# A change to a kernel

A Trainium2 kernel in raw Bass. Each change is traced through the code before it is run; then its result is given, and at the end why.

## The inputs

The reference program's inputs, by name, type and shape:

~~~text
x: float32 [64, 256, 256]
ctx_1024: float32 [64, 77, 256]
mask_BxSxS2_ik0: int32 [64, 256, 77]
g_xattn: float32 [1]
g_ffn: float32 [1]
L0_xattn_W: float32 [256, 256]
L0_xattn_b: float32 [256]
L0_ffn_weight: float32 [256, 256]
~~~

## The kernel

This version passes the check below. Lines that stand in the diff are not repeated here, as marked.

~~~python
from contextlib import ExitStack
import concourse.bass as bass
from concourse import mybir
F32 = mybir.dt.float32
F32R = mybir.dt.float32r
I32 = mybir.dt.int32
ALU = mybir.AluOpType
ACT = mybir.ActivationFunctionType
AX = mybir.AxisListType
P = 128
B = 32
N = 8
R = 4
AHEAD = 5
EPS = 1e-5
ROOT = 16.0
NEG = -1e9
DMA = 16
def flamingo_block(nc: bass.Bass, x: bass.AP, ctx: bass.AP, mask: bass.AP, g_xattn: bass.AP,
                   g_ffn: bass.AP, w_q: bass.AP, b_q: bass.AP, w_ffn: bass.AP, out: bass.AP):
    NB, S, D = x.shape
    K = ctx.shape[1]
    T = S // P
    C = D // P
    assert ROOT * ROOT == D and T == 2 and C == 2 and K <= P and NB % N == 0 and 2 * C * K <= 512 and T * D <= 512
    x_rows = x.rearrange("b (p j) d -> b p j d", j=T)
    out_rows = out.rearrange("b (p j) d -> b p j d", j=T)
    mask_pairs = mask.rearrange("b (p j) k -> p b j k", j=T)
    ctx_keys = ctx.rearrange("b k d -> k b d")
    G = P // B
    H = -(-2 * K // B)
    ctx_cols = ctx.rearrange("b k (i e) -> i (b k) e", i=G)
    wq_rows = w_q.rearrange("(p c) i -> p c i", c=C)
    with ExitStack() as stack:
        def sb(name, shape, dt=F32):
            return stack.enter_context(nc.sbuf_tensor(name, shape, dt))
        def ps(name, shape):
            return stack.enter_context(nc.psum_tensor(name, shape, F32))
        def sem(name):
            return stack.enter_context(nc.semaphore(name))
        ident = sb("ident", [P, P])
        wq_raw = sb("wq_raw", [P, C, D])
        wq_c = sb("wq_c", [P, C, D])
        wf_raw = sb("wf_raw", [P, C, D])
        wf_neg = sb("wf_neg", [P, C, D])
        wf_sign = sb("wf_sign", [P, C, D])
        wf_c = sb("wf_c", [P, C, D])
        wf_t = sb("wf_t", [P, C, D], F32R)
        row_sum = sb("row_sum", [P, 2 * C])
        row_mean = sb("row_mean", [P, 2 * C])
# ... lines 51 to 56 stand in the diff
        eps = sb("eps", [P, T])
        one = sb("one", [P, T])
        x_in = sb("x_in", [P, N, T, D])
        mask_in = sb("mask_in", [P, N, T, K], I32)
        ctx_v = sb("ctx_v", [K, N, D])
        ctx_sq = sb("ctx_sq", [P, 2, H, B, C])
        ctx_t = sb("ctx_t", [P, 2, C, H * B])
        m_sb = sb("m_sb", [P, C, R, K])
        xs = sb("xs", [P, 2, T, D])
        x_t = sb("x_t", [P, 2, C, S])
        neg_mask = sb("neg_mask", [P, 2, T, K])
        neg_l = sb("neg_l", [P, 2, T, K])
        neg_max = sb("neg_max", [P, R, T])
        prob = sb("prob", [P, 2, T, K])
        prob_sum = sb("prob_sum", [P, R, T])
        recip = sb("recip", [P, R, T])
        c1 = sb("c1", [P, R, T])
        p_t = sb("p_t", [K, 2, S])
        x1 = sb("x1", [P, R, T, D])
        x1_hi = sb("x1_hi", [P, 2, C, S], F32R)
        x1_lo = sb("x1_lo", [P, 2, C, S], F32R)
        st1 = sb("st1", [P, R, T, 3])
        ve1 = sb("ve1", [P, R, T])
        rstd1 = sb("rstd1", [P, R, T])
        mr1 = sb("mr1", [P, R, T])
        shift1 = sb("shift1", [P, R, T])
        st2 = sb("st2", [P, R, T, 3])
        ve2 = sb("ve2", [P, R, T])
        rstd2 = sb("rstd2", [P, R, T])
        c2 = sb("c2", [P, R, T])
        ffn_scaled = sb("ffn_scaled", [P, 2, D])
        y = sb("y", [P, R, T, D])
        xt_ps = ps("xt_ps", [P, C, S])
        ctx_ps = ps("ctx_ps", [P, 512])
        l_ps = ps("l_ps", [P, 512])
        pt_ps = ps("pt_ps", [P, 512])
        pv_ps = ps("pv_ps", [P, T, D])
        x1t_ps = ps("x1t_ps", [P, C, S])
        ffn_ps = [ps(f"ffn_ps{j}", [P, 512]) for j in range(T)]
        wq_loaded = sem("wq_loaded")
        bq_loaded = sem("bq_loaded")
        gates_loaded = sem("gates_loaded")
        wf_loaded = sem("wf_loaded")
        ident_ready = sem("ident_ready")
        half_ready = sem("half_ready")
# ... lines 102 to 107 stand in the diff
        wft_ready = sem("wft_ready")
        x_loaded = [sem(f"x_loaded{r}") for r in range(N)]
        mask_loaded = [sem(f"mask_loaded{h}") for h in range(N // 2)]
        ctx_loaded = [sem(f"ctx_loaded{h}") for h in range(N // 2)]
        y_stored = [sem(f"y_stored{r}") for r in range(R)]
        stats1_done = sem("stats1_done")
        ve1_done = sem("ve1_done")
        rstd1_done = sem("rstd1_done")
        mr1_done = sem("mr1_done")
        shift1_done = sem("shift1_done")
        xs_done = sem("xs_done")
# ... lines 119 to 124 stand in the diff
        pt_psum = sem("pt_psum")
        pt_done = sem("pt_done")
        recip_done = sem("recip_done")
        c1_done = sem("c1_done")
        pv_psum = sem("pv_psum")
        x1_done = sem("x1_done")
        stats2_done = sem("stats2_done")
        ve2_done = sem("ve2_done")
        rstd2_done = sem("rstd2_done")
        c2_done = sem("c2_done")
        x1t_psum = sem("x1t_psum")
        hi_done = sem("hi_done")
        lo_done = sem("lo_done")
        ffn_psum = sem("ffn_psum")
        ffn_scaled_done = sem("ffn_scaled_done")
        y_done = sem("y_done")
        y_last_done = sem("y_last_done")
        sq_loaded = [sem(f"sq_loaded{h}") for h in range(2)]
        keys_psum = sem("keys_psum")
        keys_done = sem("keys_done")
        m_psum = sem("m_psum")
        m_done = sem("m_done")
        def at_least(eng, s, value):
            if not isinstance(value, int) or value > 0:
                eng.wait_ge(s, value)
        def landed(t0, n, ring=N):
            return t0 * (DMA // ring) + DMA * (n // ring + 1)
        def squares(t0, n):
            return not isinstance(t0, int) or 4 <= t0 + n < NB - 2
        def sq_landed(t0, n):
            return t0 * (G * DMA // 4) + G * DMA * (n // 4)
        def exists(t0, n):
            return not isinstance(t0, int) or 0 <= t0 + n < NB
# ... lines 158 to 168 stand in the diff
            for t in range(LAST, END):
                slot(t - t % N, t % N)
        block = stack.enter_context(nc.Block())
        @block.sync
        def _(sp):
            def load_x(t0, n):
                sp.dma_start(x_in[:, n % N], x_rows[t0 + n]).then_inc(x_loaded[n % N], DMA)
            def load_mask(t0, n):
                i = n % N
                sp.dma_start(mask_in[:, i:i + 2],
                             mask_pairs[:, bass.ds(t0 + n, 2)]).then_inc(mask_loaded[i // 2], DMA)
            def load_ctx(t0, n):
                i = n % N
                sp.dma_start(ctx_v[:, i:i + 2],
                             ctx_keys[:, bass.ds(t0 + n, 2)]).then_inc(ctx_loaded[i // 2], DMA)
            load_x(0, 0)
            load_ctx(0, 0)
            load_x(0, 1)
            load_mask(0, 0)
            load_x(0, 2)
            load_ctx(0, 2)
            load_x(0, 3)
            load_mask(0, 2)
            load_x(0, 4)
            def load_squares(t0, n):
                h = n // 2 % 2
                for i in range(G):
                    keys = ctx_cols[i][bass.ds((t0 + n) * K, H * B)].rearrange("(h s) e -> s h e", s=B)
                    sp.dma_start(ctx_sq[i * B:(i + 1) * B, h].rearrange("p h r c -> p h (r c)"),
                                 keys).then_inc(sq_loaded[h], DMA)
            def slot(t0, r):
                t = t0 + r
                if exists(t0, r + AHEAD):
                    at_least(sp, x1_done, t - 2)
                    load_x(t0, r + AHEAD)
                if r % 2 == 0 and exists(t0, r + 4):
                    at_least(sp, pv_psum, t - 2)
                    at_least(sp, negmask_done, t - 2)
                    load_ctx(t0, r + 4)
                    load_mask(t0, r + 4)
                    if squares(t0, r + 4):
                        at_least(sp, keys_done, t + 2)
                        load_squares(t0, r + 4)
                if exists(t0, r - 3):
                    i = (r - 3) % R
                    at_least(sp, y_done, t - 2)
                    at_least(sp, y_last_done, t - 2)
                    sp.dma_start(out_rows[t - 3], y[:, i]).then_inc(y_stored[i], DMA)
            pipeline(sp, slot)
            for i in range(R):
                sp.wait_ge(y_stored[i], DMA * (NB // R))
        @block.gpsimd
        def _(pool):
            pool.memset(ident[:], 0.0).then_inc(ident_ready, 1)
            pool.memset(minus_half[:], -0.5).then_inc(half_ready, 1)
            pool.memset(eps[:], D * EPS).then_inc(half_ready, 1)
            pool.memset(one[:], 1.0 / ROOT).then_inc(half_ready, 1)
            pool.wait_ge(ident_ready, 1)
            pool.affine_select(out=ident[:], in_=ident[:], compare_op=ALU.not_equal, fill=1.0, base=0,
                               pattern=[[-1, P]], channel_multiplier=1).then_inc(ident_ready, 1)
            pool.wait_ge(half_ready, 3)
            def add_eps(st, ve, i, k, stats, ve_done):
                pool.wait_ge(stats, k)
                pool.tensor_tensor(ve[:, i], st[:, i, :, 2], eps[:], ALU.add).then_inc(ve_done, 1)
            def power(ve, res, i, k, ve_done, res_done):
                pool.wait_ge(ve_done, k)
                pool.tensor_tensor(res[:, i], ve[:, i], minus_half[:], ALU.pow).then_inc(res_done, 1)
            def negmask(n):
                pool.tensor_scalar(neg_mask[:, n % 2], mask_in[:, n % N], -1.0, NEG, ALU.add,
                                   ALU.mult).then_inc(negmask_done, 1)
            def shift(i, k):
                pool.wait_ge(rstd1_done, k)
                pool.tensor_tensor(mr1[:, i], st1[:, i, :, 1], rstd1[:, i], ALU.mult).then_inc(mr1_done, 1)
                pool.wait_ge(mr1_done, k)
                pool.tensor_tensor(shift1[:, i], one[:], mr1[:, i], ALU.subtract).then_inc(shift1_done, 1)
            def norm1(n):
# ... lines 245 to 257 stand in the diff
                    add_eps(st1, ve1, (r + 3) % R, t + 4, stats1_done, ve1_done)
                    power(ve1, rstd1, (r + 3) % R, t + 4, ve1_done, rstd1_done)
                    shift((r + 3) % R, t + 4)
                if exists(t0, r - 3):
                    i = (r - 3) % R
                    pool.wait_ge(ffn_scaled_done, t - 2)
                    if exists(t0, r - 7):
                        pool.wait_ge(y_stored[i], landed(t0, r - 7, R))
                    pool.tensor_tensor(y[:, i, T - 1], ffn_scaled[:, (r - 3) % 2], x1[:, i, T - 1],
                                       ALU.add).then_inc(y_last_done, 1)
                if exists(t0, r - 2):
                    i = (r - 2) % R
                    add_eps(st2, ve2, i, t - 1, stats2_done, ve2_done)
                    power(ve2, rstd2, i, t - 1, ve2_done, rstd2_done)
                if exists(t0, r + 1):
                    pool.wait_ge(mask_loaded[(r + 1) % N // 2], landed(t0, r + 1))
                    at_least(pool, logits_done, t)
                if exists(t0, r - 2):
                    pool.wait_ge(rstd2_done, t - 1)
# ... lines 277 to 283 stand in the diff
                if j == 0:
                    act.wait_ge(shift1_done, t0 + n + 1)
                    act.wait_ge(x_loaded[n % N], landed(t0, n))
                    at_least(act, xt_psum, t0 + n - 1)
                act.activation(xs[:, n % 2, j], x_in[:, n % N, j], ACT.Identity,
                               scale=rstd1[:, n % R, j:j + 1],
                               bias=shift1[:, n % R, j:j + 1]).then_inc(xs_done, 1)
            def keys_step(pair, count):
# ... lines 292 to 309 stand in the diff
                    ins = act.activation(wf_t[:, i], ffn_ps[i][:, 0:D], ACT.Copy)
                ins.then_inc(wft_ready, 1)
            def transposed_x(t0, n):
# ... lines 313 to 333 stand in the diff
                    at_least(act, y_last_done, t - 4)
                    act.activation(ffn_scaled[:, (r - 3) % 2], ffn_ps[T - 1][:, 0:D], ACT.Copy,
                                   scale=c2[:, (r - 3) % R, T - 1:T]).then_inc(ffn_scaled_done, 1)
                if exists(t0, r + 2):
                    scale_rows(t0, r + 2, 0)
                if exists(t0, r - 2):
                    act.wait_ge(x1t_psum, t - 1)
# ... lines 341 to 355 stand in the diff
                    m_step(1, (r // 2 + 1) % 2, t + 3)
                if exists(t0, r + 1):
# ... lines 358 to 364 stand in the diff
                dve.bn_stats(st[:, k].rearrange("p j s -> p (j s)"),
                             src[:, i].rearrange("p j d -> p d j")).then_inc(done, 1)
            def stats1(n):
                dve.wait_ge(x_loaded[n], DMA)
                moments(x_in, st1, n, n, stats1_done)
            step = [0]
            def prepared(ins):
# ... lines 372 to 381 stand in the diff
                                                              None, ALU.mult)))
# ... lines 383 to 412 stand in the diff
                    dve.wait_ge(x1_done, t - 1)
                    if exists(t0, r - 6):
# ... lines 415 to 422 stand in the diff
                    dve.wait_ge(c2_done, t - 2)
                    if exists(t0, r - 7):
                        dve.wait_ge(y_stored[i], landed(t0, r - 7, R))
                    for j in range(T - 1):
                        ins = dve.scalar_tensor_tensor(out=y[:, i, j], in0=ffn_ps[j][:, 0:D],
                                                       scalar=c2[:, i, j:j + 1], in1=x1[:, i, j],
# ... lines 429 to 476 stand in the diff
                for c in range(C):
                    for b in range(2):
                        at = (c * 2 + b) * K
                        ins = pe.transpose(ctx_ps[:, at:at + K],
# ... lines 481 to 491 stand in the diff
                for _ in range(n):
                    pe.transpose(x1t_ps[:, 0, 0:P], ident[:], ident[:])
            pe.wait_ge(ident_ready, 2)
            warm_up(16)
            pe.wait_ge(ctx_loaded[0], DMA)
            keys_step(0)
# ... lines 498 to 503 stand in the diff
                    for o in range(C):
                        ins = pe.transpose(ffn_ps[i][:, o * P:(o + 1) * P], wf_c[:, o, i * P:(i + 1) * P],
                                           ident[:])
                ins.then_inc(wft_psum, 1)
            def transpose_x(t0, n):
                pe.wait_ge(xs_done, T * (t0 + n + 1))
                at_least(pe, xt_done, t0 + n)
                for c in range(C):
                    for j in range(T):
# ... lines 513 to 535 stand in the diff
                        pe.wait_ge(m_done, t + 2)
                    at_least(pe, logits_done, t)
                if exists(t0, r - 2):
                    pe.wait_ge(x1_done, t - 1)
                    at_least(pe, lo_done, t - 2)
                for j in range(T):
                    for c in range(C):
                        last = (j, c) == (T - 1, C - 1)
                        if exists(t0, r):
                            ins = pe.matmul(l_ps[:, j * K:(j + 1) * K],
                                            x_t[:, r % 2, c, j * P:(j + 1) * P], m_sb[:, c, r % R],
                                            start=(c == 0), stop=(c == C - 1))
                            if last:
                                ins.then_inc(l_psum, 1)
                        if exists(t0, r - 2):
                            ins = pe.transpose(x1t_ps[:, c, j * P:(j + 1) * P],
# ... lines 552 to 569 stand in the diff
                    m_step(1, (r // 2 + 1) % 2, t + 3, t + 3)
                if exists(t0, r + 1):
                    transpose_x(t0, r + 1)
                if exists(t0, r - 2):
                    pe.wait_ge(lo_done, t - 1)
                    if isinstance(t, int) and t == 2:
                        pe.wait_ge(wft_ready, 1)
                    at_least(pe, y_done, t - 2)
                    at_least(pe, ffn_scaled_done, t - 2)
                    for j in range(T):
                        for n, part in enumerate((x1_hi, x1_lo)):
                            for c in range(C):
                                ins = pe.matmul(ffn_ps[j][:, 0:D], part[:, r % 2, c, j * P:(j + 1) * P],
# ... lines 583 to 589 stand in the diff
    import concourse.bacc as _bacc
    from concourse import mybir as _mybir
    from concourse.bass_utils import run_bass_kernel_spmd as _run
    nc = _bacc.Bacc("TRN2", target_bir_lowering=False, num_devices=1)
    arrays, args = {}, []
    for name in _INS:
        a = _np.ascontiguousarray(inputs[name])
        arrays[f"in_{name}_dram"] = a
        args.append(nc.dram_tensor(f"in_{name}_dram", a.shape, _mybir.dt.from_np(a.dtype), kind="ExternalInput").ap())
    out = nc.dram_tensor("out_0_dram", inputs["x"].shape, _mybir.dt.float32, kind="ExternalOutput").ap()
    flamingo_block(nc, *args, out)
    r = _run(nc, [arrays], core_ids=[0])
    return r.results[0]["out_0_dram"]
~~~

## The check

Each version is built for the chip and then run in the instruction-level simulator with its race detector on. The run must end, and the outputs must be finite and agree with the reference within bounds. A version can fail by a data race, a semaphore race, a deadlock, NaN or inf, wrong values, a read of memory that it has not written, or a refusal by the build. The simulator fills memory that was never written with NaN and refuses most reads of bytes that still belong to an earlier tile.

## Change 1, to the kernel above

~~~diff
--- before.py
+++ after.py
@@ -51,6 +51,8 @@
         bq_col = sb("bq_col", [P, C])
         g_raw = sb("g_raw", [P, 2])
         g_tanh = sb("g_tanh", [P, 2])
+        first_exp = sb("first_exp", [P, T])
+        wq_copy = sb("wq_copy", [P, D])
         gate_attn = sb("gate_attn", [P, T])
         gate_ffn = sb("gate_ffn", [P, T])
         minus_half = sb("minus_half", [P, T])
@@ -102,6 +104,7 @@
         gate_ready = sem("gate_ready")
         tanh_ready = sem("tanh_ready")
         prep_step = sem("prep_step")
+        wq_sum_done = sem("wq_sum_done")
         wq_ready = sem("wq_ready")
         wf_ready = sem("wf_ready")
         wft_psum = sem("wft_psum")
@@ -119,6 +122,7 @@
         negmask_done = sem("negmask_done")
         xt_psum = sem("xt_psum")
         xt_done = sem("xt_done")
+        xt_half_done = sem("xt_half_done")
         l_psum = sem("l_psum")
         logits_done = sem("logits_done")
         exp_done = sem("exp_done")
@@ -158,11 +162,9 @@
         FIRST = N
         LAST = NB - N
         END = NB + 3
-        def pipeline(eng, slot, after={}):
-            for t in range(FIRST):
+        def pipeline(eng, slot, begin=0):
+            for t in range(begin, FIRST):
                 slot(t - t % N, t % N)
-                if t in after:
-                    after[t]()
             with eng.Fori(FIRST // N, LAST // N) as group:
                 for r in range(N):
                     slot(group * N, r)
@@ -245,13 +247,22 @@
                 add_eps(st1, ve1, n, n + 1, stats1_done, ve1_done)
                 power(ve1, rstd1, n, n + 1, ve1_done, rstd1_done)
                 shift(n, n + 1)
+            def norm1_later(n):
+                add_eps(st1, ve1, n % R, n + 1, stats1_done, ve1_done)
+                power(ve1, rstd1, n % R, n + 1, ve1_done, rstd1_done)
+                shift(n % R, n + 1)
             norm1(0)
             norm1(1)
             pool.wait_ge(mask_loaded[0], DMA)
             negmask(0)
+            negmask(1)
             norm1(2)
-            def gates():
-                pool.wait_ge(gate_ready, 2)
+            norm1(3)
+            pool.wait_ge(mask_loaded[1], DMA)
+            pool.wait_ge(logits_done, 1)
+            negmask(2)
+            norm1_later(4)
+            pool.wait_ge(gate_ready, 2)
             def slot(t0, r):
                 t = t0 + r
                 if exists(t0, r + 3):
@@ -277,7 +288,7 @@
                     pool.tensor_tensor(c2[:, i], rstd2[:, i], gate_ffn[:], ALU.mult).then_inc(c2_done, 1)
                 if exists(t0, r + 1):
                     negmask(r + 1)
-            pipeline(pool, slot, {1: gates})
+            pipeline(pool, slot, 2)
         @block.scalar
         def _(act):
             def scale_rows(t0, n, j):
@@ -292,18 +303,24 @@
                 act.wait_ge(keys_psum, count)
                 act.activation(ctx_t[:, pair, :, 0:2 * K], ctx_ps[:, 0:C * 2 * K].rearrange("p (c k) -> p c k", c=C),
                                ACT.Copy).then_inc(keys_done, 2)
-            def m_step(c, pair, count):
+            def m_step(c, pair, count, psum=ctx_ps):
                 act.wait_ge(m_psum, count)
                 act.activation(m_sb[:, c, 2 * pair:2 * pair + 2],
-                               ctx_ps[:, 0:2 * K].rearrange("p (b k) -> p b k", b=2),
+                               psum[:, 0:2 * K].rearrange("p (b k) -> p b k", b=2),
                                ACT.Copy, scale=-ROOT).then_inc(m_done, 1)
             act.dma_start(wq_raw[:], wq_rows).then_inc(wq_loaded, DMA)
             act.dma_start(bq_col[:], b_q.rearrange("(p c) -> p c", c=C)).then_inc(bq_loaded, DMA)
+            act.wait_ge(half_ready, 3)
+            act.activation(first_exp[:], one[:], ACT.Exp)
             act.dma_start(wf_raw[:], w_ffn.rearrange("(c p) i -> p c i", c=C)).then_inc(wf_loaded, DMA)
             act.dma_start(g_raw[:, 0:1], g_xattn.partition_broadcast(P)).then_inc(gates_loaded, DMA)
             act.dma_start(g_raw[:, 1:2], g_ffn.partition_broadcast(P)).then_inc(gates_loaded, DMA)
+            act.wait_ge(wq_loaded, DMA)
+            act.activation(wq_copy[:], wq_raw[:, 1], ACT.Copy,
+                           accum_out=row_sum[:, 1:2]).then_inc(wq_sum_done, 1)
             keys_step(0, 1)
             m_step(0, 0, 1)
+            m_step(1, 0, 2, pt_ps)
             def ffn_weights():
                 act.wait_ge(wft_psum, 1)
                 for i in range(C):
@@ -313,21 +330,41 @@
                 act.wait_ge(xt_psum, t0 + n + 1)
                 at_least(act, l_psum, t0 + n - 1)
                 act.activation(x_t[:, n % 2], xt_ps[:], ACT.Copy).then_inc(xt_done, 1)
-            transposed_x(0, 0)
-            m_step(1, 0, 2)
+            def transposed_half(n):
+                act.wait_ge(xt_psum, n + 1)
+                act.activation(x_t[:, n, 0], xt_ps[:, 0], ACT.Copy).then_inc(xt_done, 1)
+            def exps(t0, r):
+                t = t0 + r
+                act.wait_ge(logits_done, t + 1)
+                at_least(act, pt_psum, t - 1)
+                for j in range(T):
+                    ins = act.activation(prob[:, r % 2, j], neg_l[:, r % 2, j], ACT.Exp, scale=-1.0,
+                                         bias=neg_max[:, r % R, j:j + 1],
+                                         accum_out=prob_sum[:, r % R, j:j + 1])
+                ins.then_inc(exp_done, 1)
+            def transposed_p(t0, n):
+                act.wait_ge(pt_psum, t0 + n + 1)
+                at_least(act, pv_psum, t0 + n - 1)
+                act.activation(p_t[:, n % 2], pt_ps[0:K, 0:S], ACT.Copy).then_inc(pt_done, 1)
+            transposed_half(0)
+            transposed_half(1)
+            exps(0, 0)
+            act.wait_ge(gates_loaded, 2 * DMA)
+            act.activation(g_tanh[:], g_raw[:], ACT.Tanh).then_inc(tanh_ready, 1)
+            keys_step(1, 2)
+            transposed_p(0, 0)
+            exps(0, 1)
+            m_step(0, 1, 3)
+            transposed_x(0, 2)
+            m_step(1, 1, 4)
             for j in range(T):
-                scale_rows(0, 1, j)
-            def gates():
-                act.wait_ge(gates_loaded, 2 * DMA)
-                act.activation(g_tanh[:], g_raw[:], ACT.Tanh).then_inc(tanh_ready, 1)
+                scale_rows(0, 3, j)
             def slot(t0, r):
                 t = t0 + r
                 if exists(t0, r - 1):
-                    act.wait_ge(pt_psum, t)
-                    at_least(act, pv_psum, t - 2)
-                    act.activation(p_t[:, (r - 1) % 2], pt_ps[0:K, 0:S], ACT.Copy).then_inc(pt_done, 1)
+                    transposed_p(t0, r - 1)
                 if r % 2 == 0 and exists(t0, r + 2) and not squares(t0, r + 2):
-                    keys_step((r // 2 + 1) % 2, 2 if t == 0 else 3)
+                    keys_step((r // 2 + 1) % 2, 3)
                 if exists(t0, r - 3):
                     act.wait_ge(c2_done, t - 2)
                     act.wait_ge(ffn_psum, t - 2)
@@ -341,15 +378,9 @@
                     at_least(act, ffn_psum, t - 3)
                     act.activation(x1_hi[:, r % 2], x1t_ps[:], ACT.Copy).then_inc(hi_done, 1)
                 if exists(t0, r):
-                    act.wait_ge(logits_done, t + 1)
-                    at_least(act, pt_psum, t - 1)
-                    for j in range(T):
-                        ins = act.activation(prob[:, r % 2, j], neg_l[:, r % 2, j], ACT.Exp, scale=-1.0,
-                                             bias=neg_max[:, r % R, j:j + 1],
-                                             accum_out=prob_sum[:, r % R, j:j + 1])
-                    ins.then_inc(exp_done, 1)
-                if isinstance(t, int) and t == 0:
-                    gates()
+                    exps(t0, r)
+                if isinstance(t, int) and t == 2:
+                    ffn_weights()
                 if r % 2 == 0 and exists(t0, r + 2):
                     m_step(0, (r // 2 + 1) % 2, t + 3)
                 if r % 2 == 1 and exists(t0, r + 1):
@@ -358,7 +389,7 @@
                     transposed_x(t0, r + 1)
                 if exists(t0, r + 2):
                     scale_rows(t0, r + 2, 1)
-            pipeline(act, slot, {1: ffn_weights})
+            pipeline(act, slot, 2)
         @block.vector
         def _(dve):
             def moments(src, st, i, k, done):
@@ -372,10 +403,59 @@
                 step[0] += 1
                 ins.then_inc(prep_step, 1)
                 return step[0]
+            def stats1_later(n):
+                dve.wait_ge(x_loaded[n], DMA)
+                dve.wait_ge(mr1_done, n - R + 1)
+                moments(x_in, st1, n, n % R, stats1_done)
+            def scale_rows(n):
+                dve.wait_ge(shift1_done, n + 1)
+                at_least(dve, xt_psum, n - 1)
+                for j in range(T):
+                    dve.tensor_scalar(xs[:, n % 2, j], x_in[:, n, j], rstd1[:, n, j:j + 1], shift1[:, n, j:j + 1],
+                                      ALU.mult, ALU.add).then_inc(xs_done, 1)
+            def transposed_half(n):
+                dve.wait_ge(xt_psum, n + 1)
+                dve.tensor_copy(x_t[:, n, 1], ffn_ps[0][:, 0:S]).then_inc(xt_half_done, 1)
+            def logits_there(t):
+                dve.wait_ge(l_psum, t + 1)
+                dve.wait_ge(negmask_done, t + 1)
+                at_least(dve, exp_done, t - 1)
+            def logits(r):
+                for j in range(T):
+                    ins = dve.tensor_tensor_reduce(out=neg_l[:, r % 2, j],
+                                                   in0=l_ps[:, j * K:(j + 1) * K],
+                                                   in1=neg_mask[:, r % 2, j], scale=1.0, scalar=3.0e38,
+                                                   op0=ALU.add, op1=ALU.min,
+                                                   accum_out=neg_max[:, r % R, j:j + 1])
+                ins.then_inc(logits_done, 1)
+            def prob_recip(t0, n):
+                dve.wait_ge(exp_done, t0 + n + 1)
+                dve.reciprocal(recip[:, n % R], prob_sum[:, n % R]).then_inc(recip_done, 1)
+            def attn_scale(t0, n):
+                dve.wait_ge(recip_done, t0 + n + 1)
+                dve.tensor_tensor(c1[:, n % R], recip[:, n % R], gate_attn[:], ALU.mult).then_inc(c1_done, 1)
+            def residual1(t0, n):
+                i = n % R
+                dve.wait_ge(pv_psum, t0 + n + 1)
+                dve.wait_ge(c1_done, t0 + n + 1)
+                at_least(dve, y_last_done, t0 + n - 3)
+                for j in range(T):
+                    ins = dve.scalar_tensor_tensor(out=x1[:, i, j], in0=pv_ps[:, j],
+                                                   scalar=c1[:, i, j:j + 1],
+                                                   in1=x_in[:, n % N, j],
+                                                   op0=ALU.mult, op1=ALU.add)
+                ins.then_inc(x1_done, 1)
+            def transposed_keys(t0, n):
+                h = n // 2 % 2
+                dve.wait_ge(sq_loaded[h], sq_landed(t0, n))
+                dve.wait_ge(m_psum, t0 + n - 1)
+                dve.transpose(ctx_t[:, h].rearrange("p c (h s) -> p h c s", s=B),
+                              ctx_sq[:, h].rearrange("p h r c -> p h c r")).then_inc(keys_done, 2)
             stats1(0)
             dve.wait_ge(wq_loaded, DMA)
-            dve.wait_ge(prep_step, prepared(dve.tensor_reduce(row_sum[:, 0:C], wq_raw[:], AX.X, ALU.add)))
+            dve.wait_ge(prep_step, prepared(dve.tensor_reduce(row_sum[:, 0:1], wq_raw[:, 0], AX.X, ALU.add)))
             dve.wait_ge(bq_loaded, DMA)
+            dve.wait_ge(wq_sum_done, 1)
             dve.wait_ge(prep_step, prepared(dve.tensor_tensor(row_sum[:, 0:C], row_sum[:, 0:C], bq_col[:],
                                                               ALU.subtract)))
             dve.wait_ge(prep_step, prepared(dve.tensor_scalar(row_mean[:, 0:C], row_sum[:, 0:C], 1.0 / D,
@@ -383,30 +463,42 @@
             for c in range(C):
                 ins = dve.tensor_scalar(wq_c[:, c], wq_raw[:, c], row_mean[:, c:c + 1], None, ALU.subtract)
             ins.then_inc(wq_ready, 1)
-            dve.wait_ge(shift1_done, 1)
+            stats1(1)
+            scale_rows(0)
+            transposed_half(0)
+            scale_rows(1)
+            stats1(2)
+            logits_there(0)
+            logits(0)
+            transposed_half(1)
+            dve.wait_ge(wf_loaded, DMA)
+            dve.wait_ge(prep_step, prepared(dve.tensor_scalar(wf_neg[:], wf_raw[:], 0.0, None, ALU.is_lt)))
+            signs = prepared(dve.scalar_tensor_tensor(out=wf_sign[:], in0=wf_raw[:], scalar=0.0, in1=wf_neg[:],
+                                                      op0=ALU.is_gt, op1=ALU.subtract))
+            logits_there(1)
+            logits(1)
+            scale_rows(2)
+            stats1(3)
+            dve.wait_ge(tanh_ready, 1)
             for j in range(T):
-                dve.tensor_scalar(xs[:, 0, j], x_in[:, 0, j], rstd1[:, 0, j:j + 1], shift1[:, 0, j:j + 1],
-                                  ALU.mult, ALU.add).then_inc(xs_done, 1)
-            stats1(1)
-            stats1(2)
-            def sign_weights():
-                dve.wait_ge(wf_loaded, DMA)
-                dve.wait_ge(prep_step, prepared(dve.tensor_scalar(wf_neg[:], wf_raw[:], 0.0, None, ALU.is_lt)))
-                dve.wait_ge(prep_step, prepared(dve.scalar_tensor_tensor(out=wf_sign[:], in0=wf_raw[:],
-                                                                         scalar=0.0, in1=wf_neg[:],
-                                                                         op0=ALU.is_gt, op1=ALU.subtract)))
-                dve.wait_ge(prep_step, prepared(dve.tensor_reduce(row_sum[:, C:2 * C], wf_sign[:], AX.X, ALU.add)))
-                dve.wait_ge(prep_step, prepared(dve.tensor_scalar(row_mean[:, C:2 * C], row_sum[:, C:2 * C],
-                                                                  1.0 / D, None, ALU.mult)))
-                for c in range(C):
-                    ins = dve.tensor_scalar(wf_c[:, c], wf_sign[:, c], row_mean[:, C + c:C + c + 1], None,
-                                            ALU.subtract)
-                ins.then_inc(wf_ready, 1)
-                dve.wait_ge(tanh_ready, 1)
-                for j in range(T):
-                    dve.tensor_copy(gate_attn[:, j:j + 1], g_tanh[:, 0:1])
-                    ins = dve.tensor_scalar(gate_ffn[:, j:j + 1], g_tanh[:, 1:2], ROOT, None, ALU.mult)
-                    ins.then_inc(gate_ready, 1)
+                dve.tensor_copy(gate_attn[:, j:j + 1], g_tanh[:, 0:1])
+                ins = dve.tensor_scalar(gate_ffn[:, j:j + 1], g_tanh[:, 1:2], ROOT, None, ALU.mult)
+                ins.then_inc(gate_ready, 1)
+            prob_recip(0, 0)
+            dve.wait_ge(gate_ready, 2)
+            attn_scale(0, 0)
+            residual1(0, 0)
+            dve.wait_ge(prep_step, signs)
+            dve.wait_ge(prep_step, prepared(dve.tensor_reduce(row_sum[:, C:2 * C], wf_sign[:], AX.X, ALU.add)))
+            dve.wait_ge(prep_step, prepared(dve.tensor_scalar(row_mean[:, C:2 * C], row_sum[:, C:2 * C],
+                                                              1.0 / D, None, ALU.mult)))
+            for c in range(C):
+                ins = dve.tensor_scalar(wf_c[:, c], wf_sign[:, c], row_mean[:, C + c:C + c + 1], None,
+                                        ALU.subtract)
+            ins.then_inc(wf_ready, 1)
+            stats1_later(4)
+            transposed_keys(0, 4)
+            stats1_later(5)
             def slot(t0, r):
                 t = t0 + r
                 if exists(t0, r - 2):
@@ -415,8 +507,7 @@
                         dve.wait_ge(ve2_done, t - 5)
                     moments(x1, st2, (r - 2) % R, (r - 2) % R, stats2_done)
                 if exists(t0, r - 1):
-                    dve.wait_ge(exp_done, t)
-                    dve.reciprocal(recip[:, (r - 1) % R], prob_sum[:, (r - 1) % R]).then_inc(recip_done, 1)
+                    prob_recip(t0, r - 1)
                 if exists(t0, r - 3):
                     i = (r - 3) % R
                     dve.wait_ge(ffn_psum, t - 2)
@@ -429,48 +520,24 @@
                                                        op0=ALU.mult, op1=ALU.add)
                     ins.then_inc(y_done, 1)
                 if exists(t0, r):
-                    dve.wait_ge(l_psum, t + 1)
-                    dve.wait_ge(negmask_done, t + 1)
-                    at_least(dve, exp_done, t - 1)
+                    logits_there(t)
                 if exists(t0, r - 1):
-                    i = (r - 1) % R
-                    dve.wait_ge(recip_done, t)
-                    dve.tensor_tensor(c1[:, i], recip[:, i], gate_attn[:], ALU.mult).then_inc(c1_done, 1)
+                    attn_scale(t0, r - 1)
                 if exists(t0, r):
-                    for j in range(T):
-                        ins = dve.tensor_tensor_reduce(out=neg_l[:, r % 2, j],
-                                                       in0=l_ps[:, j * K:(j + 1) * K],
-                                                       in1=neg_mask[:, r % 2, j], scale=1.0, scalar=3.0e38,
-                                                       op0=ALU.add, op1=ALU.min,
-                                                       accum_out=neg_max[:, r % R, j:j + 1])
-                    ins.then_inc(logits_done, 1)
+                    logits(r)
                 if exists(t0, r - 2):
                     dve.wait_ge(hi_done, t - 1)
                     dve.tensor_tensor(x1_lo[:, r % 2], x1t_ps[:], x1_hi[:, r % 2].bitcast(F32),
                                       ALU.subtract).then_inc(lo_done, 1)
                 if exists(t0, r - 1):
-                    i = (r - 1) % R
-                    dve.wait_ge(pv_psum, t)
-                    dve.wait_ge(c1_done, t)
-                    at_least(dve, y_last_done, t - 4)
-                    for j in range(T):
-                        ins = dve.scalar_tensor_tensor(out=x1[:, i, j], in0=pv_ps[:, j],
-                                                       scalar=c1[:, i, j:j + 1],
-                                                       in1=x_in[:, (r - 1) % N, j],
-                                                       op0=ALU.mult, op1=ALU.add)
-                    ins.then_inc(x1_done, 1)
-                if isinstance(t, int) and t == 0:
-                    stats1(3)
+                    residual1(t0, r - 1)
                 if exists(t0, r + 4):
                     dve.wait_ge(x_loaded[(r + 4) % N], landed(t0, r + 4))
                     at_least(dve, mr1_done, t + 1)
                     moments(x_in, st1, (r + 4) % N, (r + 4) % R, stats1_done)
                 if r % 2 == 1 and exists(t0, r + 3) and squares(t0, r + 3):
-                    h = (r + 3) // 2 % 2
-                    dve.wait_ge(sq_loaded[h], sq_landed(t0, r + 3))
-                    dve.wait_ge(m_psum, t + 2)
-                    dve.transpose(ctx_t[:, h].rearrange("p c (h s) -> p h c s", s=B), ctx_sq[:, h].rearrange("p h r c -> p h c r")).then_inc(keys_done, 2)
-            pipeline(dve, slot, {0: sign_weights})
+                    transposed_keys(t0, r + 3)
+            pipeline(dve, slot, 2)
         @block.tensor
         def _(pe):
             def keys_step(n):
@@ -481,11 +548,12 @@
                                            ctx_v[:, n + b].rearrange("k (p c) -> k c p", c=C)[:, c],
                                            ident[0:K, 0:K])
                 ins.then_inc(keys_psum, 1)
-            def m_step(c, pair, keys, count):
+            def m_step(c, pair, keys, count, psum=ctx_ps):
                 pe.wait_ge(keys_done, keys)
-                at_least(pe, m_done, count - 1)
+                if psum is ctx_ps:
+                    at_least(pe, m_done, count - 1)
                 for o in range(C):
-                    ins = pe.matmul(ctx_ps[:, 0:2 * K], wq_c[:, o, c * P:(c + 1) * P], ctx_t[:, pair, o, 0:2 * K],
+                    ins = pe.matmul(psum[:, 0:2 * K], wq_c[:, o, c * P:(c + 1) * P], ctx_t[:, pair, o, 0:2 * K],
                                     start=(o == 0), stop=(o == C - 1))
                 ins.then_inc(m_psum, 1)
             def warm_up(n):
@@ -498,6 +566,7 @@
             warm_up(6)
             pe.wait_ge(wq_ready, 1)
             m_step(0, 0, 2, 1)
+            m_step(1, 0, 2, 2, pt_ps)
             def ffn_weights():
                 pe.wait_ge(wf_ready, 1)
                 for i in range(C):
@@ -513,23 +582,61 @@
                         ins = pe.transpose(xt_ps[:, c, j * P:(j + 1) * P],
                                            xs[:, n % 2, j, c * P:(c + 1) * P], ident[:])
                 ins.then_inc(xt_psum, 1)
-            transpose_x(0, 0)
-            m_step(1, 0, 2, 2)
-            def pair_keys(t0, r):
-                pe.wait_ge(ctx_loaded[(r + 2) % N // 2], landed(t0, r + 2))
-                pe.wait_ge(m_done, t0 + r + 2)
-                keys_step((r + 2) % N)
+            def logits(t0, r):
+                t = t0 + r
+                for j in range(T):
+                    for c in range(C):
+                        ins = pe.matmul(l_ps[:, j * K:(j + 1) * K], x_t[:, r % 2, c, j * P:(j + 1) * P],
+                                        m_sb[:, c, r % R], start=(c == 0), stop=(c == C - 1))
+                ins.then_inc(l_psum, 1)
+            def transpose_p(t0, n):
+                pe.wait_ge(exp_done, t0 + n + 1)
+                at_least(pe, pt_done, t0 + n)
+                for j in range(T):
+                    ins = pe.transpose(pt_ps[0:K, j * P:(j + 1) * P], prob[:, n % 2, j], ident[:])
+                ins.then_inc(pt_psum, 1)
+            def values(t0, n):
+                i = n % N
+                pe.wait_ge(pt_done, t0 + n + 1)
+                pe.wait_ge(ctx_loaded[i // 2], landed(t0, n))
+                at_least(pe, x1_done, t0 + n)
+                for j in range(T):
+                    ins = pe.matmul(pv_ps[:, j], p_t[:, n % 2, j * P:(j + 1) * P], ctx_v[:, i],
+                                    start=True, stop=True)
+                ins.then_inc(pv_psum, 1)
+            def transpose_halves(n):
+                pe.wait_ge(xs_done, T * (n + 1))
+                for c, half in enumerate((xt_ps[:, 0], ffn_ps[0][:, 0:S])):
+                    for j in range(T):
+                        ins = pe.transpose(half[:, j * P:(j + 1) * P], xs[:, n, j, c * P:(c + 1) * P], ident[:])
+                ins.then_inc(xt_psum, 1)
+            def pair_keys(t0, n):
+                pe.wait_ge(ctx_loaded[n % N // 2], landed(t0, n))
+                pe.wait_ge(m_done, t0 + n)
+                keys_step(n % N)
+            transpose_halves(0)
+            warm_up(2)
+            pe.wait_ge(xt_done, 1)
+            pe.wait_ge(xt_half_done, 1)
+            pe.wait_ge(m_done, 2)
+            logits(0, 0)
+            transpose_halves(1)
+            pair_keys(0, 2)
+            pe.wait_ge(xt_done, 2)
+            pe.wait_ge(xt_half_done, 2)
+            pe.wait_ge(logits_done, 1)
+            logits(0, 1)
+            transpose_p(0, 0)
+            m_step(0, 1, 4, 3)
+            values(0, 0)
+            transpose_x(0, 2)
+            m_step(1, 1, 4, 4)
             def slot(t0, r):
                 t = t0 + r
-                begins = isinstance(t, int) and t == 0
                 if exists(t0, r - 1):
-                    pe.wait_ge(exp_done, t)
-                    at_least(pe, pt_done, t - 1)
-                    for j in range(T):
-                        ins = pe.transpose(pt_ps[0:K, j * P:(j + 1) * P], prob[:, (r - 1) % 2, j], ident[:])
-                    ins.then_inc(pt_psum, 1)
-                if r % 2 == 0 and exists(t0, r + 2) and not squares(t0, r + 2) and not begins:
-                    pair_keys(t0, r)
+                    transpose_p(t0, r - 1)
+                if r % 2 == 0 and exists(t0, r + 2) and not squares(t0, r + 2):
+                    pair_keys(t0, r + 2)
                 if exists(t0, r):
                     pe.wait_ge(xt_done, t + 1)
                     if r % 2 == 0:
@@ -552,18 +659,10 @@
                                                x1[:, (r - 2) % R, j, c * P:(c + 1) * P], ident[:])
                             if last:
                                 ins.then_inc(x1t_psum, 1)
-                if begins:
-                    warm_up(8)
-                    pair_keys(t0, r)
                 if exists(t0, r - 1):
-                    i = (r - 1) % N
-                    pe.wait_ge(pt_done, t)
-                    pe.wait_ge(ctx_loaded[i // 2], landed(t0, r - 1))
-                    at_least(pe, x1_done, t - 1)
-                    for j in range(T):
-                        ins = pe.matmul(pv_ps[:, j], p_t[:, (r - 1) % 2, j * P:(j + 1) * P], ctx_v[:, i],
-                                        start=True, stop=True)
-                    ins.then_inc(pv_psum, 1)
+                    values(t0, r - 1)
+                if isinstance(t, int) and t == 2:
+                    ffn_weights()
                 if r % 2 == 0 and exists(t0, r + 2):
                     m_step(0, (r // 2 + 1) % 2, t + 4, t + 3)
                 if r % 2 == 1 and exists(t0, r + 1):
@@ -583,7 +682,7 @@
                                                 wf_t[:, c], start=(n == 0 and c == 0),
                                                 stop=(n == 1 and c == C - 1))
                     ins.then_inc(ffn_psum, 1)
-            pipeline(pe, slot, {1: ffn_weights})
+            pipeline(pe, slot, 2)
 _INS = ["x", "ctx_1024", "mask_BxSxS2_ik0", "g_xattn", "g_ffn", "L0_xattn_W", "L0_xattn_b", "L0_ffn_weight"]
 def kernel(**inputs):
     import numpy as _np
~~~

### Trace

1. The hunks in order.
- New SBUF `first_exp`, `wq_copy`; new semaphores `wq_sum_done`, `xt_half_done`.
- `pipeline` takes `begin`; `after` goes.
- Pool: norms 0..4 and negmasks 0..2 unrolled, slots start at 2.
- ACT: an early Exp, half of the wq sum, `m_step` from `pt_ps`, half copies of `x_t`, exps 0 and 1, the second key pair, `scale_rows(0, 3)`; `ffn_weights` moves to t = 2.
- DVE: `row_sum` split, rows 0..2 scaled, half copies from `ffn_ps[0]`, logits 0 and 1, gates, `residual1(0, 0)`, stats 3..5, `transposed_keys(0, 4)`.
- PE: `m_step(1, 0, ...)` into `pt_ps`, `transpose_halves` into `xt_ps[:, 0]` and `ffn_ps[0]`, tiles 0 and 1 unrolled, slots from 2.

2. Space and operands. The growth is 8 + 1024 bytes per partition, small. PSUM still has eight banks. `first_exp` reads `one`; `act.wait_ge(half_ready, 3)` covers all three memsets. `wq_copy` waits `wq_loaded`. ScalarE and VectorE may both read PSUM, so both halves of the copy are legal. No Pool operand is in PSUM.

3. The weight sum. ACT writes `row_sum[:, 1:2]`, DVE writes `row_sum[:, 0:1]`. Can the subtract read column 1 early? It stands after the `prep_step` wait for the reduce, the `bq_loaded` wait and `dve.wait_ge(wq_sum_done, 1)`. Both columns have landed. It closes.

4. First key pair. PE `m_step(0, 0, 2, 1)` waits `keys_done` 2 and writes `ctx_ps`; `m_step(1, 0, 2, 2, pt_ps)` writes another bank, which has no earlier reader. `transpose_p(0, 0)` overwrites `pt_ps` only after `pe.wait_ge(m_done, 2)`. `pair_keys(0, 2)` rewrites `ctx_ps` after `m_done` 2.

5. The halves. `transpose_halves(0)` needs `xs_done` 2, from DVE `scale_rows(0)`, which waits `shift1_done` 1. ACT copies `xt_ps[:, 0]` to `x_t[:, 0, 0]`; DVE copies `ffn_ps[0]` to `x_t[:, 0, 1]`. PE waits `xt_done` 1 and `xt_half_done` 1 before `logits(0, 0)`, and thus before `transpose_halves(1)` overwrites both banks. That second call needs `xs_done` 4, and DVE issues `scale_rows(1)` right after its first half copy. PE then waits both counts at 2 and `logits_done` 1 before `l_ps` is rewritten. No bank has a PE write beside an open read.

6. `xs_done` has two producers. Could ACT's rows of tile 3 satisfy the wait for 6? ACT reaches `scale_rows(0, 3, j)` only after `transposed_x(0, 2)` waited `xt_psum` 3, and PE gives that after `xs_done` 6, six DVE increments. So 8 comes strictly later. DVE `scale_rows(2)` rewrites `xs[:, 0]` under `xt_psum` 1; ACT rewrites `xs[:, 1]` under `xt_psum` 2. Both match their readers.

7. `keys_done` also has two producers: ACT gives 2 and 4, DVE `transposed_keys(0, 4)` gives 6. Could 4 be reached by DVE first? It waits `m_psum` 0 + 4 - 1 = 3; PE's third `m_step` waits `keys_done` 4. So ACT's second comes first. The same wait protects `ctx_t[:, 0]`, read by `m_psum` 1 and 2. `sq_landed(0, 4)` = 64 is the full sum of the four DMAs, all issued by SP slot 0 after `keys_done` 2.

8. Ring reuse in Pool. `norm1_later(4)` rewrites `rstd1[:, 0]` and `shift1[:, 0]`, read by DVE `scale_rows(0)`. It waits `stats1_done` 5, which DVE issues after `l_psum` 2, hence after `xs_done` 4 was seen by PE. `stats1_later(4)` rewrites `st1[:, 0]` under `mr1_done` 1 and `stats1_later(5)` under 2. Slot 2 norms tile 5 at count 6; tile 6 in slot 3 follows stats issued after `l_psum` 3, so row 2 has been read. `negmask(2)` rewrites `neg_mask[:, 0]` after `logits_done` 1; slot 2's `negmask(3)` waits 2.

9. Deadlock walk. DVE reaches `logits(0)` on PE's `l_psum` 1 and Pool's first negmask, then the half copy on `xt_psum` 2, which PE gives before needing `logits_done` 1. ACT: `transposed_half(1)`, exps 0, tanh, `keys_step(1, 2)` on PE's `pair_keys`, issued already. PE: `logits(0, 1)`, `transpose_p(0, 0)`, `m_step(0, 1, 4, 3)`, `values(0, 0)` on ACT's `pt_done` 1. DVE `logits(1)` needs `negmask_done` 2; Pool issues `negmask(1)` before it blocks in `norm1(3)`. `scale_rows(2)` needs norm 2, given after `stats1(2)`. `stats1(3)` precedes the tanh wait and frees norm 3. ACT passes exps 1 (`logits_done` 2), m 3, `transposed_x(0, 2)`, m 4 and `scale_rows(0, 3)` on `shift1_done` 4. PE's `m_step(1, 1, 4, 4)` needs `m_done` 3, already issued by ACT. No cycle appears.

10. Gates and residual. `gate_ready` 2 is waited by DVE before `attn_scale(0, 0)` reads `gate_attn`; the second copy stands ahead of the instruction that gives the second count, on a strict FIFO engine. `residual1(0, 0)` waits `pv_psum` 1 and `c1_done` 1. The sign matrix: `signs` is the newest `prep_step` value and is waited before the reduce; no other `prepared` lies between.

11. Hand-over at slot 2. PE's m counts: prologue 1..4, then `t + 3` = 5 with `keys_done` 6. ACT's `m_step` waits 5. DVE's stats go on with tile 6, Pool's negmask with 3, ACT's rows with 4. PE `values(0, 1)` waits `pt_done` 2 and `x1_done` 1, ACT having begun the slot with `transposed_p(0, 1)`. Every skipped part of slots 0 and 1 has one prologue call. In the tail `keys_step(..., 3)` is still the third `keys_psum`.

12. `ffn_weights` at t = 2. PE overwrites `ffn_ps[0]` after `xt_half_done` 2. ACT reads on `wft_psum` 1, after its exps of slot 2. PE needs `wf_ready`, issued before DVE enters its slots, and no later ACT work. The first ffn matmul, also t = 2, waits `wft_ready` 1 before it writes the bank. Order and data hold.

13. Slot-2 reuse. `transposed_x(0, 2)` rewrites `x_t[:, 0]`, its second half from DVE before, under `l_psum` 1; PE had waited `xt_half_done` 1 before that matmul, so write and write are ordered. `exps(0, 2)` rewrites `prob[:, 0]` under `pt_psum` 1, `logits(2)` rewrites `neg_l[:, 0]` under `exp_done` 1.

14. SP starts at slot 0 unchanged. `load_x(8)` at t = 3 waits `x1_done` 1, after the DVE stats and scaling of tile 0. `load_mask(8)` waits `negmask_done` 2 and `load_ctx(8)` `pv_psum` 2. All readers are covered.

15. Weighing. No fault was found. The riskiest new access is `ffn_ps[0]` as a second transpose bank, closed by `pe.wait_ge(xt_half_done, 2)`; next are the two-producer counts, closed by `xt_psum` 3 and `m_psum` 3. Unprinted slot lines remain a small risk. The forecast is a pass.

Verdict before the run: it passes the check (chance of passing: 88 in 100).

### Result

The version passed the check. It also gave the right result on a Trainium2 chip.

## Why change 1 passed

A near version failed with a data race:

~~~text
PsumBankConflict: PSUM bank conflict (core 0): Activation READ(xt_ps) and the earlier DVE READ(xt_ps) both use PSUM bank 0, partitions 0-31, and nothing orders them: the earlier instruction is DVE instruction #10 and engine Activation is only synchronized with DVE instructions through #9.
Prior Instruction I-1613 : DVE TensorCopy wait:S[xt_psum]>=1 out=[dt.float32@x_t_set+256:[[1024, 128], [1, 256]]] in=[dt.float32@xt_ps_set+256:[[512, 128], [1, 256]]]  update:S[xt_half_done]++1
[cut]
~~~

From that version to this one (the hunks that bear on the fault; 3 others are left out):

~~~diff
--- before.py
+++ after.py
@@ -416,10 +416,10 @@
             def transposed_half(n):
                 dve.wait_ge(xt_psum, n + 1)
-                dve.tensor_copy(x_t[:, n, 1], xt_ps[:, 1]).then_inc(xt_half_done, 1)
-            def logits(t0, r):
-                t = t0 + r
+                dve.tensor_copy(x_t[:, n, 1], ffn_ps[0][:, 0:S]).then_inc(xt_half_done, 1)
+            def logits_there(t):
                 dve.wait_ge(l_psum, t + 1)
                 dve.wait_ge(negmask_done, t + 1)
                 at_least(dve, exp_done, t - 1)
+            def logits(r):
                 for j in range(T):
                     ins = dve.tensor_tensor_reduce(out=neg_l[:, r % 2, j],
@@ -601,9 +605,15 @@
                                     start=True, stop=True)
                 ins.then_inc(pv_psum, 1)
+            def transpose_halves(n):
+                pe.wait_ge(xs_done, T * (n + 1))
+                for c, half in enumerate((xt_ps[:, 0], ffn_ps[0][:, 0:S])):
+                    for j in range(T):
+                        ins = pe.transpose(half[:, j * P:(j + 1) * P], xs[:, n, j, c * P:(c + 1) * P], ident[:])
+                ins.then_inc(xt_psum, 1)
             def pair_keys(t0, n):
                 pe.wait_ge(ctx_loaded[n % N // 2], landed(t0, n))
                 pe.wait_ge(m_done, t0 + n)
                 keys_step(n % N)
-            transpose_x(0, 0)
+            transpose_halves(0)
             warm_up(2)
             pe.wait_ge(xt_done, 1)
@@ -611,5 +621,5 @@
             pe.wait_ge(m_done, 2)
             logits(0, 0)
-            transpose_x(0, 1)
+            transpose_halves(1)
             pair_keys(0, 2)
             pe.wait_ge(xt_done, 2)
~~~

The easiest place to break is the copy of `x_t` split between two engines. After one `xt_psum` increment, ACT runs `x_t[:, n, 0], xt_ps[:, 0]` and DVE runs `x_t[:, n, 1], ffn_ps[0][:, 0:S]`. Each waits only for PE, so nothing orders the two reads. They are safe because `enumerate((xt_ps[:, 0], ffn_ps[0][:, 0:S]))` in `transpose_halves` puts the halves in different banks.

In the near version `transpose_x` filled both halves of `xt_ps` and DVE copied `xt_ps[:, 1]`. The message shows 512 fp32 per partition, one 2 KiB bank, and a DVE read at offset 256 waiting `xt_psum>=1`. ACT's read of `xt_ps`, likely that of `transposed_half(0)`, was synchronized with DVE only through #9, and the copy is #10. Disjoint columns do not help.

The rule comes from the message, and the PSUM page of the Trainium skill agrees: two engines on one bank and quadrant collide, reads against reads included. The near version on a chip: not run.

PE rewrites both banks only after `xt_done` and `xt_half_done` reach 1. The weight transposes take `ffn_ps[0]` after `pe.wait_ge(xt_half_done, 2)`.

The trace in hindsight. The forecast was right. Step 5 decided it: it placed the ACT and DVE copies in two banks and closed PE's rewrites. It tested only "a PE write beside an open read". It did not ask whether the two unordered reads could meet in one bank, which is the near version's fault. Step 15 named the right buffer, but its line, `pe.wait_ge(xt_half_done, 2)`, guards later overwrites and not the read pair. The pass settles, for the simulator, the doubt in step 15 over slot lines not printed; the correct chip run agrees.

To carry over. When a PSUM evacuation is split between ScalarE and VectorE on one producer semaphore, check that the halves lie in different banks or quadrants, or that a wait orders the two reads; disjoint columns are not enough.
